# A change to a kernel

A Trainium2 kernel in raw Bass. Each change is traced through the code before it is run; then its result is given, and at the end why.

## The inputs

From the reference program:

~~~python
kernel_name = 'mk_vit_tower_cls_d1_tok_img768_r4_6757f8'
~~~

The reference program's inputs, by name, type and shape:

~~~text
x: float32 [64, 3, 96, 96]
cls_tok: float32 [1, 1, 192]
L0_tok_W: float32 [192, 768]
L0_tok_b: float32 [192]
L0_tok_pos: float32 [1, 36, 192]
L0_attn_time_maa_x: float32 [1, 1, 192]
L0_attn_time_maa_w: float32 [1, 1, 192]
L0_attn_time_maa_k: float32 [1, 1, 192]
L0_attn_time_maa_v: float32 [1, 1, 192]
L0_attn_time_maa_r: float32 [1, 1, 192]
L0_attn_time_maa_g: float32 [1, 1, 192]
L0_attn_maa_w1: float32 [192, 160]
L0_attn_maa_w2: float32 [5, 32, 192]
L0_attn_time_decay: float32 [1, 1, 192]
L0_attn_decay_w1: float32 [192, 64]
L0_attn_decay_w2: float32 [64, 192]
L0_attn_lucid_temp: float32 [1, 12, 1, 1]
L0_attn_Wr: float32 [192, 192]
L0_attn_Wk: float32 [192, 192]
L0_attn_Wv: float32 [192, 192]
L0_attn_Wg: float32 [192, 192]
L0_attn_Wo: float32 [192, 192]
L0_attn_ln_w: float32 [192]
L0_attn_ln_b: float32 [192]
L0_ffn_w_fc: float32 [768, 192]
L0_ffn_b_fc: float32 [768]
L0_ffn_w_proj: float32 [192, 768]
L0_ffn_b_proj: float32 [192]
L0_ffn_alpha_e: float32 [3]
L0_ffn_alpha_r: float32 [3]
~~~

## The kernel

This version passes the check below. Parts that the changes do not touch are left out, as marked.

~~~python
from contextlib import ExitStack
import numpy as np
import concourse.bass as bass
from concourse import mybir
from concourse.alu_op_type import AluOpType as ALU
F32 = mybir.dt.float32
U32 = mybir.dt.uint32
ACT = mybir.ActivationFunctionType
B, CH, IMG, PATCH, D = 64, 3, 96, 16, 192
HP = IMG // PATCH
NPT = HP * HP
T = NPT + 1
MID = T // 2
H, K = 12, 16
HD = D // 2
FK = CH * PATCH * PATCH // 128
NB = 8
NC = B // NB
TC = NB * T
PC = NB * NPT
PP = NB // 2
TP = 64
Q = HD // 32
NMIX, MR = 5, 32
DDEC = 64
HT = H * T
NSYS = 128
NG = B // 2 * H // NSYS
GR = 2 * NSYS
W = T + K
# ... lines 31 to 38 left out
V_TOKB, V_CLS, V_MAA, V_TD, V_LNW, V_LNB, V_PAR, V_POS = 0, 2, 4, 16, 18, 20, 22, 24
V_N = V_POS + 2 * NPT
def group_chunk(g):
    return -(-(NSYS * (g + 1)) // (H * PP)) - 1
def pieces(first, n):
    a = first % GR
    m = min(n, GR - a)
    return [(a, 0, m)] + ([(0, m, n - m)] if m < n else [])
def bands(m):
# ... lines 48 to 59 stand in the diff
    for k in range(T - 1):
        n = len(bands(T - 1 - k))
        out += [(k, "outer", b) for b in range(n)] + [(k, "subtract", b) for b in range(min(n, 2))]
        out += [(k + 1, "recip", 0)] + [(k, "subtract", b) for b in range(2, n)]
# ... lines 64 to 78 stand in the diff
    def add(self, key, read):
        self.index[key] = len(self.tasks)
        self.tasks.append(read)
    def slot(self, key):
        return self.index[key] % self.slots
# ... lines 84 to 88 left out
def vit_tower(nc, patches, chan, wtok, w1, w2a, w2b, dw1, dw2, wkvrg, wo, wfc, bfc, wproj, bproj, alphas,
# ... lines 90 to 94 left out
    with ctx:
        def sem(name):
            return ctx.enter_context(nc.semaphore(name))
        def sb(name, shape, dt=F32, where=ctx):
            return where.enter_context(nc.sbuf_tensor(name, shape, dt))
# ... lines 100 to 110 left out
        tri_s = sb("tri_s", [128, T], U32)
# ... lines 112 to 119 left out
        sysm = sb("sysm", [NSYS, 2, 2, T, W])
        nrm = sb("nrm", [NSYS, 2, T])
        rdiag = sb("rdiag", [NSYS, 2, 2, T])
        outer = sb("outer", [NSYS, 2880])
        outer_b = sb("outer_b", [NSYS, 2 * (T - 1) * K])
# ... lines 125 to 154 left out
        at = sa("at", [128, PP, HT])
# ... lines 156 to 191 left out
        bank = [ctx.enter_context(nc.psum_tensor(f"bank{i}", [128, 1024], F32)) for i in range(4)]
        def pair_of(i):
            return bank[i][:, :].rearrange("p (h c) -> p h c", h=2)
        chan_loaded, wtok_loaded, w_loaded = sem("chan_loaded"), sem("wtok_loaded"), sem("w_loaded")
        memset_done, prep_done, temp_act, temp_ready = sem("memset_done"), sem("prep_done"), sem("temp_act"), sem("temp_ready")
        pat_loaded, h_ready, h_spilled = sem("pat_loaded"), sem("h_ready"), sem("h_spilled")
        xc_ready, sq_ready, rstd_log, rstd_ready = sem("xc_ready"), sem("sq_ready"), sem("rstd_log"), sem("rstd_ready")
        xn_ready, nbr_ready, dx_ready, xxx_ready = sem("xn_ready"), sem("nbr_ready"), sem("dx_ready"), sem("xxx_ready")
        m_ready, prod_ready, xs_ready = sem("m_ready"), sem("prod_ready"), sem("xs_ready")
        dect_ready, ew_ready, cs_ready = sem("dect_ready"), sem("ew_ready"), sem("cs_ready")
        cdiff_ready, clip_ready, e_ready = sem("cdiff_ready"), sem("clip_ready"), sem("e_ready")
        k_ready, r_ready, v_ready = sem("k_ready"), sem("r_ready"), sem("v_ready")
        th_ready, gate_ready, gate_spilled = sem("th_ready"), sem("gate_ready"), sem("gate_spilled")
        decayed_ready, f_ready = sem("decayed_ready"), sem("f_ready")
        at_ready, at_spilled = sem("at_ready"), sem("at_spilled")
# ... lines 207 to 214 stand in the diff
        c1_made, c2_made = sem("c1_made"), sem("c2_made")
        y_ready, yT_ready, yc_ready, sqc_ready, rsc_log, rsc_ready = (sem("y_ready"), sem("yT_ready"), sem("yc_ready"),
                                                                      sem("sqc_ready"), sem("rsc_log"), sem("rsc_ready"))
        yn_ready, affine_ready, z_ready = sem("yn_ready"), sem("affine_ready"), sem("z_ready")
        h1_ready, hc_ready, sq2_ready, rs2_log, rs2_ready = (sem("h1_ready"), sem("hc_ready"), sem("sq2_ready"),
                                                             sem("rs2_log"), sem("rs2_ready"))
# ... lines 221 to 233 stand in the diff
            return next((g for g in range(NG) if group_chunk(g) == c3), None)
        def mix_count(c, n):
            return NMIX * c + n + 1
        def heads_count(c, p, q):
            return Q * (PP * c + p) + q + 1
        ring1, ring2, aux = Ring(1), Ring(2), Ring(2)
        for i in range(NC + 2):
            c1, c2, c3 = iteration(i)
# ... lines 242 to 254 left out
            if c3 is not None:
                for p in range(PP):
                    for q in range(Q):
                        aux.add(("heads", c3, p, q), (at_ready, heads_count(c3, p, q)))
                g = completed(c3)
                if g is not None:
# ... lines 261 to 270 stand in the diff
                    ringc2.add(("wo", d2), (h1_ready, d2 + 1))
                if d3 is not None:
                    ringc2.add(("fc", d3, 0), (hact_ready, FC // 2 * d3 + 1))
                if d1 is not None:
                    ringc1.add(("yT", d1), (yT_ready, d1 + 1))
                if d2 is not None:
# ... lines 277 to 279 left out
                if d1 is not None:
                    ringc1.add(("gmean", d1), (yc_ready, d1 + 1))
                if d2 is not None:
                    ringc2.add(("lvar", d2), (rs2_log, d2 + 1))
                if d3 is not None:
                    ringc2.add(("fc", d3, 2), (hact_ready, FC // 2 * d3 + 3))
                if d1 is not None:
# ... lines 287 to 311 stand in the diff
            eng.wait_ge(aux_made, aux.made(("heads", NC - 1, PP - 1, Q - 1)))
            eng.wait_ge(decayed_ready, 4 * NC)
            eng.wait_ge(at_ready, Q * PP * NC)
            eng.wait_ge(r_ready, NC)
            eng.wait_ge(e_ready, 4 * NC)
            eng.wait_ge(clip_ready, 2 * NC)
            eng.wait_ge(gate_ready, NC)
            eng.wait_ge(h_spilled, 16 * NC)
            eng.wait_ge(gate_spilled, 16 * NC)
            eng.wait_ge(at_spilled, 32 * NC)
# ... lines 322 to 327 left out
        def _(sp):
# ... lines 329 to 336 left out
            for i in range(NC + 2):
                c1, c2, c3 = iteration(i)
# ... lines 339 to 347 left out
                if c3 is not None:
                    sp.wait_ge(at_ready, Q * PP * (c3 + 1))
                    for b2 in range(2):
                        sp.dma_start(at_dram[c3, b2], at[TP * b2:TP * b2 + T, :, :].rearrange("p a t -> p (a t)")
                                     ).then_inc(at_spilled, 16)
            phase_a_over(sp)
            for dst, src in ((wfc_s[:, :, :], wfc), (wpr_s[:, :, :], wproj), (bfc_s[:, :], bfc), (bpr_s[:, :], bproj),
# ... lines 355 to 362 stand in the diff
                        for b2 in range(2):
                            sp.dma_start(atc[TP * b2:TP * b2 + T, :, 0:HT],
                                         at_dram[d1, b2].rearrange("p (a t) -> p a t", a=PP)).then_inc(at_loaded, 16)
# ... lines 366 to 371 left out
                    if d3 is not None:
                        sp.wait_ge(osb_ready, d3 + 1)
                        for n, t0, nt in tokens(d3):
                            sp.dma_start(out[TC * d3 + t0:TC * d3 + t0 + nt, :], osb[0:nt, n, :]).then_inc(out_stored, 16)
            sp.wait_ge(out_stored, 16 * NC * len(tokens(0)))
        @block.tensor
        def _(pe):
# ... lines 379 to 382 left out
            r1 = pair_of(0)
# ... lines 384 to 486 left out
            for i in range(NC + 2):
                c1, c2, c3 = iteration(i)
# ... lines 489 to 551 left out
            def solution(g):
                for j in range(NTV // 2):
                    o = c1slot(("solution", g, j))
                    if j == 0:
                        pe.wait_ge(xpose_ready, g + 1)
                    for n in range(8):
                        last = nc.tensor.transpose(o[:, n // 4, 128 * (n % 4):128 * (n % 4 + 1)],
                                                   xpose[:, 8 * j + n, :, :].rearrange("p b t -> p (b t)"), ident_s[:, :])
                    last.then_inc(c1_made, 1)
            def apply_a(c):
# ... lines 562 to 564 left out
                for p in range(PP):
                    for b2 in range(2):
                        rows = slice(TP * b2, TP * b2 + T)
# ... lines 568 to 606 left out
            def ffn_out(c):
                o = c2slot(("proj", c))
                pe.wait_ge(hact_ready, FC // 2 * (c + 1))
                for n, t0, nt in tokens(c):
                    dst = o[0:nt, n // 2, D * (n % 2):D * (n % 2 + 1)]
                    for f in range(FC):
                        mm(dst, hact[:, f, t0:t0 + nt], wpr_s[:, f, :], f == 0, False)
                    for half in range(2):
# ... lines 615 to 624 stand in the diff
                    if d3 is not None:
                        ffn_in(d3, 0)
                    if d1 is not None:
                        turn_y(d1)
                    if d2 is not None:
# ... lines 630 to 643 left out
        def _(act):
            r1, a = pair_of(0), nc.scalar.activation
# ... lines 646 to 704 left out
            def decay_factors(c, e):
# ... lines 706 to 709 left out
                src, scale = ((ew, 1.0), (ew, -1.0), (cs, -1.0), (cs, 1.0))[e]
# ... lines 711 to 721 left out
            def copy_r(c):
# ... lines 723 to 725 left out
                for par in range(2):
                    last = nc.scalar.activation(rpar[:, par], slot2(("r", c))[0:HD, :, 0:TC], ACT.Copy,
                                                scale=chan_s[:, V_PAR + par:V_PAR + par + 1])
                last.then_inc(r_ready, 1)
            def copy_matrices(c, p):
                first = H * (PP * c + p)
# ... lines 732 to 765 left out
            def prepare(g):
                act.wait_ge(prep_dve, 6 * g + 1)
                a(nrm[:, :, :], nrm[:, :, :], ACT.Sqrt).then_inc(prep_act, 1)
                act.wait_ge(prep_dve, 6 * g + 4)
                act.wait_ge(temp_ready, 1)
                a(sysm[:, g % 2, :, :, 0:T], sysm[:, g % 2, :, :, 0:T], ACT.Exp, scale=temp[:, g:g + 1]).then_inc(prep_act, 1)
            def solution_out(g):
                wait_solved(act, g)
                if g > 0:
                    act.wait_ge(c1_made, ringc1.made(("solution", g - 1, NTV // 2 - 1)))
                else:
                    act.wait_ge(c_memset, 1)
                for b2 in range(2):
                    last = nc.scalar.copy(xpose[:, :, b2, 0:T], sysm[:, g % 2, b2, :, T:W].rearrange("p t k -> p k t"))
                last.then_inc(xpose_ready, 1)
            def solution_in(g):
                for j in range(NTV // 2):
                    act.wait_ge(c1_made, ringc1.made(("solution", g, j)))
                    for n in range(2):
                        k0 = 8 * j + 4 * n
                        last = nc.scalar.copy(pv[:, g, :, k0:k0 + 4].rearrange("p s k -> p k s"),
                                              pair_of(1)[:, n, :].rearrange("p (k s) -> p k s", k=4))
                    last.then_inc(pv_ready, 1)
            for i in range(NC + 2):
                c1, c2, c3 = iteration(i)
                if c3 is not None:
                    copy_matrices(c3, 0)
# ... lines 793 to 799 stand in the diff
                if c3 is not None:
                    copy_matrices(c3, 1)
                if c1 is not None:
# ... lines 803 to 820 left out
                g = None if c3 is None else completed(c3)
                if g is not None and g < 2:
                    fill(g)
# ... lines 824 to 830 stand in the diff
                if c > 0:
                    act.wait_ge(c1_made, ringc1.made(("yT", c - 1)))
                nc.scalar.copy(ysb[:, :, :].rearrange("p (n m) d -> p n (m d)", n=2), c1p[:, :, 0:2 * D]
                               ).then_inc(y_ready, 1)
            def copy_yT(c):
                act.wait_ge(c1_made, ringc1.made(("yT", c)))
# ... lines 837 to 842 left out
            def square_y(c):
                act.wait_ge(yc_ready, c + 1)
                if c > 0:
                    act.wait_ge(c1_made, ringc1.made(("gvar", c - 1)))
# ... lines 847 to 866 left out
            def inverse_std_h(c):
# ... lines 868 to 874 left out
                a(rs2[:, :], rs2[:, :], ACT.Exp, scale=-0.5).then_inc(rs2_ready, 1)
            def gelu(c, j):
# ... lines 877 to 881 left out
                for n in range(2):
                    f = 2 * j + n
# ... lines 884 to 895 stand in the diff
                    if d1 is not None:
                        copy_yT(d1)
                    if d2 is not None:
                        square_h(d2)
                    if d3 is not None:
# ... lines 901 to 911 left out
        def _(pool):
            tt = nc.gpsimd.tensor_tensor
# ... lines 914 to 925 left out
            def mixed(c, n):
                pool.wait_ge(prod_ready, mix_count(c, n))
                slot = (NMIX * c + n) % 2
# ... lines 929 to 958 left out
            def decayed(c, e):
                pool.wait_ge(e_ready, 4 * c + e + 1)
                if e == 0:
                    pool.wait_ge(k_ready, c + 1)
                    pool.wait_ge(r_ready, c + 1)
                    if c > 0:
                        pool.wait_ge(aux_made, aux.made(("heads", c - 1, PP - 1, Q - 1)))
                f = ex[:, e % 2]
                if e % 2 == 0:
                    f2 = f.unsqueeze(1).broadcast_to([HD, 2, 2, TC])
                    last = tt(re[:, e // 2], rpar[:, :, :, :], f2, ALU.mult)
# ... lines 970 to 1017 stand in the diff
            nc.gpsimd.memset(ones_s[:, :], 1.0).then_inc(c_memset, 1)
            def gated(c):
                pool.wait_ge(affine_ready, c + 1)
                pool.wait_ge(gate_loaded, 16 * (c + 1))
# ... lines 1022 to 1033 stand in the diff
            r1 = pair_of(0)
            def slot2(key):
                return pair_of(1 + ring2.slot(key))
# ... lines 1037 to 1039 left out
            for half in range(2):
                ts(posb[:, half, :], chan_s[:, V_POS + NPT * half:V_POS + NPT * (half + 1)],
                   chan_s[:, V_TOKB + half:V_TOKB + half + 1], None, ALU.add).then_inc(prep_done, 1)
# ... lines 1043 to 1086 left out
            def product(c, n):
                key, m = ("mix", c, n), MIXES[n]
                dve.wait_ge(ring2_made, ring2.made(key))
                count = mix_count(c, n)
                if count > 2:
                    dve.wait_ge(xs_ready, count - 2)
# ... lines 1093 to 1105 left out
            def clip(c):
                for n, x in enumerate((ew, cs)):
                    dve.wait_ge(cdiff_ready, 3 * c + 2 + n)
                    ts(x[:, :, :], x[:, :, :], -60.0, 60.0, ALU.max, ALU.min).then_inc(clip_ready, 1)
            def gated(c):
# ... lines 1111 to 1126 stand in the diff
            def prepare(g):
                m = sysm[:, g % 2, :, :, 0:T]
                n0 = 6 * g
                dve.wait_ge(sys_filled, NFILL * (g + 1))
                ts(nrm[:, :, :], diagonal(g), 1e-24, None, ALU.max).then_inc(prep_dve, 1)
                dve.wait_ge(prep_act, 2 * g + 1)
                nc.vector.reciprocal(nrm[:, :, :], nrm[:, :, :]).then_inc(prep_dve, 1)
                dve.wait_ge(prep_dve, n0 + 2)
                rows = nrm[:, :, :].unsqueeze(3).broadcast_to([NSYS, 2, T, T])
                cols = nrm[:, :, :].unsqueeze(2).broadcast_to([NSYS, 2, T, T])
                tt(m, m, rows, ALU.mult).then_inc(prep_dve, 1)
                dve.wait_ge(prep_dve, n0 + 3)
                tt(m, m, cols, ALU.mult).then_inc(prep_dve, 1)
                dve.wait_ge(prep_act, 2 * g + 2)
                ts(m, m, float(np.exp(-20.0)), float(np.exp(20.0)), ALU.max, ALU.min).then_inc(prep_dve, 1)
                dve.wait_ge(prep_dve, n0 + 5)
# ... lines 1143 to 1201 stand in the diff
                    embedded(c1)
                    if c1 == 0:
                        dve.wait_ge(w_loaded, 16 * 12)
                        ts(wo_s[:, :, :], wo_s[:, :, :], 0.5, None, ALU.mult).then_inc(prep_done, 1)
                        dve.wait_ge(temp_act, 3)
                        ts(lucid_s[:, :], lucid_s[:, :], 0.0, None, ALU.max).then_inc(prep_done, 1)
                        dve.wait_ge(prep_done, 4)
                        tt(temp[:, :], lucid_s[:, :], tmp3[:, 0, :], ALU.add).then_inc(temp_ready, 1)
# ... lines 1210 to 1255 stand in the diff
            tt(aij[:, :], alph_s[:, 0:1], alph_s[:, 1:2], ALU.mult).then_inc(prep_done, 1)
            dve.wait_ge(prep_done, 5)
            ts(adin[:, :], din_s[:, :], aij[:, 0:1], None, ALU.mult).then_inc(ffn_prep, 1)
# ... lines 1259 to 1262 left out
            tt(wpr_s[:, 0:2, :], wpr_s[:, 0:2, :], c1p[:, :, 0:D], ALU.mult).then_inc(ffn_prep, 1)
# ... lines 1264 to 1268 left out
            tt(bpr_s[:, :], bpr_s[:, :], c1p[0:1, 1, 0:D], ALU.mult).then_inc(ffn_prep, 1)
            def centre_y(c):
                dve.wait_ge(c1_made, ringc1.made(("gmean", c)))
                if c > 0:
                    dve.wait_ge(z_ready, c)
                dve.wait_ge(yT_ready, c + 1)
                tt(yc[:, :, :], yT[:, :, :], c1p[0:HD, :, 0:TC], ALU.subtract).then_inc(yc_ready, 1)
            def normalise_y(c):
                dve.wait_ge(rsc_ready, c + 1)
                tt(yc[:, :, :], yc[:, :, :], rsc[:, :, :], ALU.mult).then_inc(yn_ready, 1)
            def residual(c):
                dve.wait_ge(c2_made, ringc2.made(("wo", c)))
                dve.wait_ge(hin_loaded, 16 * (c + 1))
                if c > 1:
                    dve.wait_ge(c2_made, ringc2.made(("proj", c - 2)))
                tt(h1[:, c % 2], hin[:, :, :], c2p[ringc2.slot(("wo", c))][0:HD, :, 0:TC], ALU.add).then_inc(h1_ready, 1)
            def centre_h(c):
                dve.wait_ge(c2_made, ringc2.made(("lmean", c)))
                if c > 0:
                    dve.wait_ge(sq2_ready, c)
                dve.wait_ge(h1_ready, c + 1)
                tt(hc[:, :, :], h1[:, c % 2], c2p[ringc2.slot(("lmean", c))][0:HD, 0:1, 0:TC].broadcast_to([HD, 2, TC]),
                   ALU.subtract).then_inc(hc_ready, 1)
            def normalise_h(c):
                dve.wait_ge(rs2_ready, c + 1)
                if c > 1:
                    dve.wait_ge(c2_made, ringc2.made(("fc", c - 2, FC // 2 - 1)))
                tt(hn[:, c % 2], hc[:, :, :], rs2[:, :].unsqueeze(1).broadcast_to([HD, 2, TC]), ALU.mult
                   ).then_inc(hn_ready, 1)
            def copy_out(c):
                dve.wait_ge(c2_made, ringc2.made(("proj", c)))
                if c > 0:
                    dve.wait_ge(out_stored, 16 * 3 * c)
                src = c2p[ringc2.slot(("proj", c))]
# ... lines 1303 to 1338 stand in the diff
    a = {k: np.asarray(v) for k, v in inputs.items()}
    def halves(v):
        v = v.reshape(v.shape[:-1] + (2, HD))
        return np.moveaxis(v, -1, 0)
    def rows(w):
# ... lines 1344 to 1351 left out
    heads = np.arange(HD) // K
# ... lines 1353 to 1383 left out
~~~

## The check

Each version is built for the chip and then run in the instruction-level simulator with its race detector on. The run must end, and the outputs must be finite and agree with the reference within bounds. A version can fail by a data race, a semaphore race, a deadlock, NaN or inf, wrong values, a read of memory that it has not written, or a refusal by the build. The simulator fills memory that was never written with NaN and refuses most reads of bytes that still belong to an earlier tile.

## Change 1, to the kernel above

~~~diff
--- before.py
+++ after.py
@@ -48,12 +48,14 @@
     n = 3 if m >= 24 else 2 if m >= 10 else 1
     cuts = [m * j // n for j in range(n + 1)]
     return list(zip(cuts[:-1], cuts[1:]))
-def cuts(n, work):
-    total, done, out = sum(work), 0, [0]
+def cuts(shares, work):
+    total, done, share, out = sum(work), 0, 0, [0]
+    ends = [sum(shares[:n + 1]) * total / sum(shares) for n in range(len(shares))]
     for i, w in enumerate(work):
         done += w
-        while len(out) <= n and done * n >= total * len(out):
+        while len(out) <= len(shares) and done >= ends[len(out) - 1] - w / 2:
             out.append(i + 1)
+    out[-1:] = [len(work)] if len(out) == len(shares) + 1 else [out[-1]] + [len(work)] * (len(shares) + 1 - len(out))
     return out
 def pivot_steps():
     out = [(0, "recip", 0), (0, "scale", 0)]
@@ -64,15 +66,25 @@
         if k + 1 < T - 1:
             out += [(k + 1, "scale", 0)]
     return out
-STEPS = pivot_steps()
-STEP_AT = {step: n for n, step in enumerate(STEPS)}
-def step_work(k, kind, band):
+DVE_COLS = (8, 8, 8)
+def back_steps():
+    return [(T, "rows", 0)] + [(k, kind, 0) for k in range(T - 1, 0, -1) for kind in ("back_outer", "back_subtract")]
+def dve_work(g, k, kind, band):
+    c = DVE_COLS[g]
     if kind in ("recip", "scale"):
         return 100
+    if kind == "rows":
+        return 70 + 2 * T * c
+    if kind in ("back_outer", "back_subtract"):
+        return 120 + 2 * k * c
     r0, r1 = bands(T - 1 - k)[band]
-    return 70 + 2 * (r1 - r0) * (W - k - 1 - r0)
-STEP_WORK = [step_work(*step) for step in STEPS]
-BACK_WORK = [k for k in range(T - 1, 0, -1)]
+    return 70 + 2 * (r1 - r0) * (T + c - k - 1 - r0)
+DVE_STEPS = [pivot_steps() + (back_steps() if c else []) for c in DVE_COLS]
+STEP_AT = [{step: n for n, step in enumerate(steps)} for steps in DVE_STEPS]
+DVE_WORK = [[dve_work(g, *step) for step in steps] for g, steps in enumerate(DVE_STEPS)]
+POOL_STEPS = [(k, kind, 0) for k in range(T - 1) for kind in ("outer", "subtract")] + back_steps()
+POOL_WORK = [200 + (T if kind == "rows" else T - 1 - k if kind in ("outer", "subtract") else k) * 36
+             for k, kind, _ in POOL_STEPS]
 class Ring:
     def __init__(self, slots):
         self.slots, self.tasks, self.index = slots, [], {}
@@ -207,8 +219,8 @@
         ring1_made, ring2_made, aux_made = sem("ring1_made"), sem("ring2_made"), sem("aux_made")
         sys_filled = sem("sys_filled")
         prep_dve, prep_act = sem("prep_dve"), sem("prep_act")
-        elim_step = sem("elim_step")
-        back_step = sem("back_step")
+        dve_step = sem("dve_step")
+        pool_step = sem("pool_step")
         xpose_ready, pv_ready = sem("xpose_ready"), sem("pv_ready")
         ffnw_loaded, c_memset, ffn_made, ffn_prep = sem("ffnw_loaded"), sem("c_memset"), sem("ffn_made"), sem("ffn_prep")
         at_loaded, gate_loaded, hin_loaded = sem("at_loaded"), sem("gate_loaded"), sem("hin_loaded")
@@ -221,13 +233,44 @@
         hn_ready, hact_ready, osb_ready, out_stored = sem("hn_ready"), sem("hact_ready"), sem("osb_ready"), sem("out_stored")
         NTG, NTV = -(-T // 4), K // 4
         NFILL = NTG + NTV
-        SLOTS = 12
-        SOLVE_AT = {0: (5, 3 * SLOTS, 3 * SLOTS), 1: (8, 2 * SLOTS, 5 * SLOTS // 2)}
-        SEGMENTS = ((0, 2), (2, 5), (5, 8))
-        def c_iterations(segment):
-            first, end = SEGMENTS[segment]
-            for j in range(first, end + 2):
-                yield tuple(j - d if first <= j - d < end else None for d in range(3))
+        DVE_SHARES = ((4,) + 4 * (4,) + (3,) + 3 * (4,) + (3, 4, 3, 4) + 3 * (4,) + (3, 4) + 3 * (4,) + (30,), 21 * (6,))
+        SLOTS, POOL_SLOTS, C_SLOTS = 21, 7, 7
+        DVE_PLACES = ((5 * SLOTS, 8 * SLOTS - 1), (8 * SLOTS, 11 * SLOTS), (11 * SLOTS, 15 * SLOTS - 6))
+        POOL_PACE, POOL_LAG = (4500, 12000), 1
+        def dve_plan():
+            plan = {}
+            for g, (first, end) in enumerate(DVE_PLACES):
+                c = cuts([DVE_SHARES[place >= SLOTS * (NC + 2)][place % SLOTS] for place in range(first, end)], DVE_WORK[g])
+                for n in range(end - first):
+                    plan.setdefault(first + n, []).append((g, c[n], c[n + 1]))
+            return plan
+        def pool_plan(plan):
+            given = {(g, n): place for place, parts in plan.items() for g, n0, n1 in parts for n in range(n0, n1)}
+            todo = [(g, n) for g in range(NG) if DVE_COLS[g] < K for n in range(len(POOL_STEPS))]
+            out, place = {}, 0
+            while todo:
+                work = 0
+                while todo and work < POOL_PACE[place >= POOL_SLOTS * (NC + 2)]:
+                    g, n = todo[0]
+                    k, kind, _ = POOL_STEPS[n]
+                    needed = {"outer": (k, "scale", 0), "rows": (T - 1, "recip", 0)}.get(kind)
+                    if needed and given[g, STEP_AT[g][needed]] * POOL_SLOTS > (place - POOL_LAG) * SLOTS:
+                        break
+                    parts = out.setdefault(place, [])
+                    if parts and parts[-1][0] == g:
+                        parts[-1] = (g, parts[-1][1], n + 1)
+                    else:
+                        parts.append((g, n, n + 1))
+                    work += POOL_WORK[n]
+                    todo.pop(0)
+                place += 1
+            return out
+        dve_parts = dve_plan()
+        pool_parts = pool_plan(dve_parts)
+        def c_iteration(j):
+            return tuple(j - d if 0 <= j - d < NC else None for d in range(3))
+        def group_needed(c):
+            return next((g for g in range(NG) if NSYS * g // (H * PP) == c), None)
         def iteration(i):
             return (i if i < NC else None, i - 1 if 0 <= i - 1 < NC else None, i - 2 if 0 <= i - 2 < NC else None)
         def completed(c3):
@@ -261,10 +304,12 @@
                     for j in range(NFILL):
                         aux.add(("fill", g, j), (sys_filled, NFILL * g + j + 1))
         ringc1, ringc2 = Ring(1), Ring(3)
-        for seg in range(len(SEGMENTS)):
-            for j in range(NTV // 2):
-                ringc1.add(("solution", seg, j), (pv_ready, NTV // 2 * seg + j + 1))
-            for d1, d2, d3 in c_iterations(seg):
+        for i in range(NC + 2):
+                d1, d2, d3 = c_iteration(i)
+                g = None if d1 is None else group_needed(d1)
+                if g is not None:
+                    for j in range(NTV // 2):
+                        ringc1.add(("solution", g, j), (pv_ready, NTV // 2 * g + j + 1))
                 if d1 is not None:
                     ringc1.add(("y", d1), (y_ready, d1 + 1))
                 if d2 is not None:
@@ -287,25 +332,16 @@
                     ringc1.add(("gvar", d1), (rsc_log, d1 + 1))
                 if d3 is not None:
                     ringc2.add(("proj", d3), (osb_ready, d3 + 1))
-        elim_at = {}
-        count = 0
-        for g in range(NG):
-            elim_at[g, "start"] = count
-            count += len(STEPS) + 1
-            elim_at[g, "scaled"] = count
-            if g == NG - 1:
-                count += 2 * (T - 1)
-                elim_at[g, "solved"] = count
-        back_at = {g: 2 * (T - 1) * (g + 1) for g in range(NG - 1)}
+        dve_at = [sum(len(steps) for steps in DVE_STEPS[:g]) for g in range(NG + 1)]
+        pool_at = [sum(len(POOL_STEPS) for c in DVE_COLS[:g] if c < K) for g in range(NG + 1)]
         def wait_free(eng, ring, key):
             read = ring.before(key)
             if read is not None:
                 eng.wait_ge(*read)
         def wait_solved(eng, g):
-            if g < NG - 1:
-                eng.wait_ge(back_step, back_at[g])
-            else:
-                eng.wait_ge(elim_step, elim_at[g, "solved"])
+            eng.wait_ge(dve_step, dve_at[g + 1])
+            if DVE_COLS[g] < K:
+                eng.wait_ge(pool_step, pool_at[g + 1])
         def phase_a_over(eng):
             eng.wait_ge(ring1_made, len(ring1.tasks))
             eng.wait_ge(ring2_made, len(ring2.tasks))
@@ -355,8 +391,8 @@
                              (alph_s[:, :], alphas), (din_s[:, :], din), (hout_s[:, :], hout)):
                 sp.dma_start(dst, src).then_inc(ffnw_loaded, 16)
             sp.wait_ge(c_memset, 1)
-            for seg in range(len(SEGMENTS)):
-                for d1, d2, d3 in c_iterations(seg):
+            for i in range(NC + 2):
+                    d1, d2, d3 = c_iteration(i)
                     if d1 is not None:
                         if d1 > 0:
                             sp.wait_ge(c1_made, ringc1.made(("y", d1 - 1)))
@@ -615,10 +651,11 @@
                         mm(dst[:, HD * half:HD * (half + 1)], h1[:, c % 2, half, t0:t0 + nt], ident_s[0:HD, 0:HD], False, False)
                     last = mm(dst, ones_s[:, 0:nt], bpr_s[:, :], False, True)
                 last.then_inc(c2_made, 1)
-            for seg in range(len(SEGMENTS)):
-                solution(seg)
-                for d1, d2, d3 in c_iterations(seg):
+            for i in range(NC + 2):
+                    d1, d2, d3 = c_iteration(i)
                     if d1 is not None:
+                        if group_needed(d1) is not None:
+                            solution(group_needed(d1))
                         apply_a(d1)
                     if d2 is not None:
                         attention_out(d2)
@@ -793,7 +830,7 @@
                 if c1 is not None:
                     square(c1)
                 for g in range(NG - 1):
-                    if i == SOLVE_AT[g][0]:
+                    if i == DVE_PLACES[g][0] // SLOTS:
                         prepare(g)
                 if c2 is not None:
                     decay_tanh(c2)
@@ -824,7 +861,6 @@
             phase_a_over(act)
             solution_out(0)
             fill(2)
-            prepare(2)
             c1p, c2p = pair_of(1), (pair_of(0), pair_of(2), pair_of(3))
             def copy_y(c):
                 act.wait_ge(c1_made, ringc1.made(("y", c)))
@@ -884,12 +920,16 @@
                     last = a(hact[:, f, :], c2p[ringc2.slot(("fc", c, j))][:, n, 0:TC], ACT.Gelu_apprx_tanh,
                              bias=bfc_s[:, f:f + 1])
                 last.then_inc(hact_ready, 1)
-            for seg in range(len(SEGMENTS)):
-                if seg > 0:
-                    solution_out(seg)
-                solution_in(seg)
-                for d1, d2, d3 in c_iterations(seg):
+            for i in range(NC + 2):
+                    d1, d2, d3 = c_iteration(i)
+                    if NC + 2 + i == DVE_PLACES[2][0] // SLOTS:
+                        prepare(2)
                     if d1 is not None:
+                        g = group_needed(d1)
+                        if g is not None:
+                            if g > 0:
+                                solution_out(g)
+                            solution_in(g)
                         copy_y(d1)
                     if d3 is not None:
                         gelu(d3, 0)
@@ -970,48 +1010,59 @@
                 else:
                     last = tt(ke[:, e // 2, :, 0:TC], kp[:, :, 0:TC], f, ALU.mult)
                 last.then_inc(decayed_ready, 1)
-            def back_substitute(g, k_from, k_to):
-                m = sysm[:, g % 2]
-                step = 2 * (T - 1) * g + 2 * (T - 1 - k_from)
-                if k_from == T - 1:
-                    pool.wait_ge(elim_step, elim_at[g, "scaled"])
-                for k in range(k_from, k_to, -1):
-                    if step > 0:
-                        pool.wait_ge(back_step, step)
-                    o = outer_b[:, 0:2 * k * K].rearrange("p (b i c) -> p b i c", b=2, c=K)
-                    u = m[:, :, k, 0:k].unsqueeze(3).broadcast_to([NSYS, 2, k, K])
-                    x = m[:, :, k, T:W].unsqueeze(2).broadcast_to([NSYS, 2, k, K])
-                    tt(o, u, x, ALU.mult).then_inc(back_step, 1)
-                    pool.wait_ge(back_step, step + 1)
-                    v = m[:, :, 0:k, T:W]
-                    tt(v, v, o, ALU.subtract).then_inc(back_step, 1)
-                    step += 2
-            def back_part(g, part, n):
-                b = cuts(n, BACK_WORK)
-                back_substitute(g, T - 1 - b[part], T - 1 - b[part + 1])
-            def back_0(i, slot):
-                if i == 8:
-                    back_part(0, slot, 12)
+            def pool_solve(g, first, end):
+                c = DVE_COLS[g]
+                if c == K:
+                    return
+                m, n0 = sysm[:, g % 2], pool_at[g]
+                for n in range(first, end):
+                    k, kind, _ = POOL_STEPS[n]
+                    if kind == "outer":
+                        pool.wait_ge(dve_step, dve_at[g] + STEP_AT[g][k, "scale", 0] + 1)
+                    if n0 + n > 0:
+                        pool.wait_ge(pool_step, n0 + n)
+                    v, rows = m[:, :, :, T + c:W], slice(k + 1, T) if kind in ("outer", "subtract") else slice(0, k)
+                    if kind == "rows":
+                        pool.wait_ge(dve_step, dve_at[g] + STEP_AT[g][T - 1, "recip", 0] + 1)
+                        tt(v, v, rdiag[:, g % 2].unsqueeze(3).broadcast_to([NSYS, 2, T, K - c]), ALU.mult
+                           ).then_inc(pool_step, 1)
+                        continue
+                    count = rows.stop - rows.start
+                    o = outer_b[:, 0:2 * count * (K - c)].rearrange("p (b i c) -> p b i c", b=2, c=K - c)
+                    if kind in ("outer", "back_outer"):
+                        u = m[:, :, rows, k] if kind == "outer" else m[:, :, k, rows]
+                        tt(o, u.unsqueeze(3).broadcast_to([NSYS, 2, count, K - c]),
+                           v[:, :, k].unsqueeze(2).broadcast_to([NSYS, 2, count, K - c]), ALU.mult).then_inc(pool_step, 1)
+                    else:
+                        tt(v[:, :, rows], v[:, :, rows], o, ALU.subtract).then_inc(pool_step, 1)
+            def solve(i, slot):
+                for part in pool_parts.get(POOL_SLOTS * i + slot, ()):
+                    pool_solve(*part)
             for i in range(NC + 2):
                 c1, c2, c3 = iteration(i)
                 if c2 is not None:
                     mixed(c2, 0)
                     mixed(c2, 1)
-                    back_0(i, 0)
+                solve(i, 0)
+                solve(i, 1)
+                if c2 is not None:
                     mixed(c2, 2)
-                    back_0(i, 1)
+                solve(i, 2)
                 if c1 is not None:
                     neighbours(c1)
                 if c2 is not None:
                     mixed(c2, 3)
-                    back_0(i, 2)
+                solve(i, 3)
+                if c2 is not None:
                     decay_sums(c2)
+                solve(i, 4)
+                if c2 is not None:
                     mixed(c2, 4)
-                    back_0(i, 3)
+                solve(i, 5)
+                if c2 is not None:
                     for e in range(4):
                         decayed(c2, e)
-            for part in range(4, 12):
-                back_part(0, part, 12)
+                solve(i, 6)
             phase_a_over(pool)
             nc.gpsimd.memset(xpose[:, :, :, :], 0.0)
             nc.gpsimd.memset(atc[:, :, :], 0.0)
@@ -1022,12 +1073,13 @@
                 if c > 1:
                     pool.wait_ge(c2_made, ringc2.made(("wo", c - 2)))
                 tt(z[:, c % 2], yc[:, :, :], gin[:, :, :], ALU.mult).then_inc(z_ready, 1)
-            for seg in range(len(SEGMENTS)):
-                for n, (d1, _, _) in enumerate(c_iterations(seg)):
-                    if seg == 0:
-                        back_part(1, n, 4)
-                    if d1 is not None:
-                        gated(d1)
+            for i in range(NC + 2):
+                for slot in range(POOL_SLOTS // 2):
+                    solve(NC + 2 + i, slot)
+                if c_iteration(i)[0] is not None:
+                    gated(i)
+                for slot in range(POOL_SLOTS // 2, POOL_SLOTS):
+                    solve(NC + 2 + i, slot)
         @block.vector
         def _(dve):
             tt, ts, stt = nc.vector.tensor_tensor, nc.vector.tensor_scalar, nc.vector.scalar_tensor_tensor
@@ -1111,16 +1163,18 @@
                 dve.wait_ge(th_ready, c + 1)
                 stt(out=gate[:, :, :], in0=th[:, :, :], scalar=1.0, in1=slot2(("g", c))[0:HD, :, 0:TC], op0=ALU.add,
                     op1=ALU.mult).then_inc(gate_ready, 1)
-            def backward_half(c, p):
+            def backward_half(i, c, p, slot):
                 for q in range(Q):
-                    key = ("heads", c, p, q)
-                    dve.wait_ge(f_ready, heads_count(c, p, q))
-                    s = aux.slot(key)
-                    nc.vector.copy_predicated(
-                        at[:, p, :].rearrange("p (a h t) -> p a h t", a=2, t=T)[:, :, 2 * q:2 * q + 2, :],
-                        tri_s[:, :].unsqueeze(1).unsqueeze(1).broadcast_to([128, 2, 2, T]),
-                        bank[3][:, 512 * s + 8 * T:512 * s + 12 * T].rearrange("p (a h t) -> p a h t", a=2, t=T)
-                        ).then_inc(at_ready, 1)
+                    if c is not None:
+                        key = ("heads", c, p, q)
+                        dve.wait_ge(f_ready, heads_count(c, p, q))
+                        s = aux.slot(key)
+                        nc.vector.copy_predicated(
+                            at[:, p, :].rearrange("p (a h t) -> p a h t", a=2, t=T)[:, :, 2 * q:2 * q + 2, :],
+                            tri_s[:, :].unsqueeze(1).unsqueeze(1).broadcast_to([128, 2, 2, T]),
+                            bank[3][:, 512 * s + 8 * T:512 * s + 12 * T].rearrange("p (a h t) -> p a h t", a=2, t=T)
+                            ).then_inc(at_ready, 1)
+                    solve(i, slot + q)
             def diagonal(g):
                 flat = sysm[:, g % 2].rearrange("p b i j -> p b (i j)")
                 return flat[:, :, 0:(T - 1) * (W + 1) + 1:W + 1]
@@ -1143,59 +1197,52 @@
                 ts(diagonal(g), diagonal(g), 1.0, None, ALU.add).then_inc(prep_dve, 1)
                 dve.wait_ge(prep_dve, n0 + 6)
             def eliminate(g, first, end):
-                m, rd, n0 = sysm[:, g % 2], rdiag[:, g % 2], elim_at[g, "start"]
-                for k, kind, band in STEPS[first:end]:
+                m, rd, n0, c = sysm[:, g % 2], rdiag[:, g % 2], dve_at[g], DVE_COLS[g]
+                at, v = STEP_AT[g], m[:, :, :, T:T + c]
+                def after(k, kind, band=0):
+                    dve.wait_ge(dve_step, n0 + at[k, kind, band] + 1)
+                for k, kind, band in DVE_STEPS[g][first:end]:
                     rest = T - 1 - k
                     if kind == "recip":
                         if k > 0:
-                            dve.wait_ge(elim_step, n0 + STEP_AT[k - 1, "subtract", 0] + 1)
-                        nc.vector.reciprocal(rd[:, :, k:k + 1], m[:, :, k, k:k + 1]).then_inc(elim_step, 1)
-                        continue
-                    if kind == "scale":
-                        dve.wait_ge(elim_step, n0 + STEP_AT[k, "recip", 0] + 1)
+                            after(k - 1, "subtract")
+                        nc.vector.reciprocal(rd[:, :, k:k + 1], m[:, :, k, k:k + 1]).then_inc(dve_step, 1)
+                    elif kind == "scale":
+                        after(k, "recip")
                         tt(m[:, :, k + 1:T, k], m[:, :, k, k + 1:T], rd[:, :, k:k + 1].broadcast_to([NSYS, 2, rest]),
-                           ALU.mult).then_inc(elim_step, 1)
-                        continue
-                    used = sum(2 * (b1 - b0) * (W - k - 1 - b0) for b0, b1 in bands(rest)[:band])
-                    r0, r1_ = bands(rest)[band]
-                    rows, cols = r1_ - r0, W - (k + 1 + r0)
-                    o = outer[:, used:used + 2 * rows * cols].rearrange("p (b i j) -> p b i j", b=2, j=cols)
-                    if kind == "outer":
-                        dve.wait_ge(elim_step, n0 + STEP_AT[k, "scale", 0] + 1)
-                        tt(o, m[:, :, k + 1 + r0:k + 1 + r1_, k].unsqueeze(3).broadcast_to([NSYS, 2, rows, cols]),
-                           m[:, :, k, k + 1 + r0:W].unsqueeze(2).broadcast_to([NSYS, 2, rows, cols]), ALU.mult
-                           ).then_inc(elim_step, 1)
+                           ALU.mult).then_inc(dve_step, 1)
+                    elif kind == "rows":
+                        after(T - 1, "recip")
+                        tt(v, v, rd.unsqueeze(3).broadcast_to([NSYS, 2, T, c]), ALU.mult).then_inc(dve_step, 1)
+                    elif kind in ("back_outer", "back_subtract"):
+                        o = outer[:, 0:2 * k * c].rearrange("p (b i c) -> p b i c", b=2, c=c)
+                        if kind == "back_outer":
+                            after(*((k + 1, "back_subtract") if k < T - 1 else (T, "rows")))
+                            tt(o, m[:, :, k, 0:k].unsqueeze(3).broadcast_to([NSYS, 2, k, c]),
+                               v[:, :, k].unsqueeze(2).broadcast_to([NSYS, 2, k, c]), ALU.mult).then_inc(dve_step, 1)
+                        else:
+                            after(k, "back_outer")
+                            tt(v[:, :, 0:k], v[:, :, 0:k], o, ALU.subtract).then_inc(dve_step, 1)
                     else:
-                        dve.wait_ge(elim_step, n0 + STEP_AT[k, "outer", band] + 1)
-                        a_ = m[:, :, k + 1 + r0:k + 1 + r1_, k + 1 + r0:W]
-                        tt(a_, a_, o, ALU.subtract).then_inc(elim_step, 1)
-            def scale_rows(g):
-                v = sysm[:, g % 2, :, :, T:W]
-                dve.wait_ge(elim_step, elim_at[g, "scaled"] - 1)
-                tt(v, v, rdiag[:, g % 2].unsqueeze(3).broadcast_to([NSYS, 2, T, K]), ALU.mult).then_inc(elim_step, 1)
-            def back_substitute(g, k_from, k_to):
-                m = sysm[:, g % 2]
-                n = elim_at[g, "scaled"] + 2 * (T - 1 - k_from)
-                for k in range(k_from, k_to, -1):
-                    dve.wait_ge(elim_step, n)
-                    o = outer[:, 0:2 * k * K].rearrange("p (b i c) -> p b i c", b=2, c=K)
-                    u = m[:, :, k, 0:k].unsqueeze(3).broadcast_to([NSYS, 2, k, K])
-                    x = m[:, :, k, T:W].unsqueeze(2).broadcast_to([NSYS, 2, k, K])
-                    tt(o, u, x, ALU.mult).then_inc(elim_step, 1)
-                    dve.wait_ge(elim_step, n + 1)
-                    v = m[:, :, 0:k, T:W]
-                    tt(v, v, o, ALU.subtract).then_inc(elim_step, 1)
-                    n += 2
+                        end_ = T + c
+                        used = sum(2 * (b1 - b0) * (end_ - k - 1 - b0) for b0, b1 in bands(rest)[:band])
+                        r0, r1_ = bands(rest)[band]
+                        rows, cols = r1_ - r0, end_ - (k + 1 + r0)
+                        o = outer[:, used:used + 2 * rows * cols].rearrange("p (b i j) -> p b i j", b=2, j=cols)
+                        if kind == "outer":
+                            after(k, "scale")
+                            tt(o, m[:, :, k + 1 + r0:k + 1 + r1_, k].unsqueeze(3).broadcast_to([NSYS, 2, rows, cols]),
+                               m[:, :, k, k + 1 + r0:end_].unsqueeze(2).broadcast_to([NSYS, 2, rows, cols]), ALU.mult
+                               ).then_inc(dve_step, 1)
+                        else:
+                            after(k, "outer", band)
+                            a_ = m[:, :, k + 1 + r0:k + 1 + r1_, k + 1 + r0:end_]
+                            tt(a_, a_, o, ALU.subtract).then_inc(dve_step, 1)
             def solve(i, slot):
-                for g, (i0, n_parts, total) in SOLVE_AT.items():
-                    part = SLOTS * (i - i0) + slot
-                    if 0 <= part < n_parts:
-                        if part == 0:
-                            prepare(g)
-                        b = cuts(total, STEP_WORK)
-                        eliminate(g, b[part], b[part + 1])
-                        if part == total - 1:
-                            scale_rows(g)
+                for g, first, end in dve_parts.get(SLOTS * i + slot, ()):
+                    if first == 0:
+                        prepare(g)
+                    eliminate(g, first, end)
             for i in range(NC + 2):
                 c1, c2, c3 = iteration(i)
                 if c1 is not None:
@@ -1210,46 +1257,36 @@
                 if c2 is not None:
                     product(c2, 0)
                     product(c2, 1)
-                if c3 is not None:
-                    backward_half(c3, 0)
+                solve(i, 0)
+                backward_half(i, c3, 0, 1)
                 if c1 is not None:
                     centre(c1)
-                solve(i, 0)
+                solve(i, 4)
                 if c2 is not None:
                     product(c2, 2)
-                solve(i, 1)
-                if c3 is not None:
-                    backward_half(c3, 1)
-                solve(i, 2)
+                solve(i, 5)
+                backward_half(i, c3, 1, 6)
                 if c1 is not None:
                     normalised(c1)
-                solve(i, 3)
+                solve(i, 9)
                 if c2 is not None:
                     product(c2, 3)
-                solve(i, 4)
+                solve(i, 10)
                 if c1 is not None:
                     difference(c1)
-                solve(i, 5)
+                solve(i, 11)
                 if c2 is not None:
                     scan(c2)
-                solve(i, 6)
-                if c3 is not None:
-                    backward_half(c3, 2)
-                solve(i, 7)
+                solve(i, 12)
+                backward_half(i, c3, 2, 13)
                 if c2 is not None:
                     gated(c2)
                     product(c2, 4)
-                solve(i, 8)
+                solve(i, 16)
                 if c2 is not None:
                     clip(c2)
-                solve(i, 9)
-                if c3 is not None:
-                    backward_half(c3, 3)
-                solve(i, 10)
-                solve(i, 11)
-            rest = cuts(SOLVE_AT[1][2], STEP_WORK)[SOLVE_AT[1][1]]
-            eliminate(1, rest, len(STEPS))
-            scale_rows(1)
+                backward_half(i, c3, 3, 17)
+                solve(i, 20)
             c1p, c2p = pair_of(1), (pair_of(0), pair_of(2), pair_of(3))
             phase_a_over(dve)
             dve.wait_ge(ffnw_loaded, 16 * 7)
@@ -1303,36 +1340,29 @@
                 for n, _, nt in tokens(c):
                     last = nc.vector.tensor_copy(osb[0:nt, n, :], src[0:nt, n // 2, D * (n % 2):D * (n % 2 + 1)])
                 last.then_inc(osb_ready, 1)
-            prepare(NG - 1)
-            def last_group(seg, slot):
-                if seg == 0:
-                    b = cuts(4 * 6, STEP_WORK)
-                    eliminate(NG - 1, b[slot], b[slot + 1])
-                    if slot == 4 * 6 - 1:
-                        scale_rows(NG - 1)
-                elif seg == 1:
-                    b = cuts(5 * 6, BACK_WORK)
-                    back_substitute(NG - 1, T - 1 - b[slot], T - 1 - b[slot + 1])
-            for seg in range(len(SEGMENTS)):
-                for n, (d1, d2, d3) in enumerate(c_iterations(seg)):
-                    last_group(seg, 6 * n)
-                    if d2 is not None:
-                        residual(d2)
-                    last_group(seg, 6 * n + 1)
-                    if d2 is not None:
-                        centre_h(d2)
-                    last_group(seg, 6 * n + 2)
-                    if d1 is not None:
-                        centre_y(d1)
-                    last_group(seg, 6 * n + 3)
-                    if d2 is not None:
-                        normalise_h(d2)
-                    last_group(seg, 6 * n + 4)
-                    if d1 is not None:
-                        normalise_y(d1)
-                    last_group(seg, 6 * n + 5)
-                    if d3 is not None:
-                        copy_out(d3)
+            for i in range(NC + 2):
+                d1, d2, d3 = c_iteration(i)
+                def steps(slot):
+                    for n in range(SLOTS * slot // 6, SLOTS * (slot + 1) // 6):
+                        solve(NC + 2 + i, n)
+                steps(0)
+                if d2 is not None:
+                    residual(d2)
+                steps(1)
+                if d2 is not None:
+                    centre_h(d2)
+                steps(2)
+                if d1 is not None:
+                    centre_y(d1)
+                steps(3)
+                if d2 is not None:
+                    normalise_h(d2)
+                steps(4)
+                if d1 is not None:
+                    normalise_y(d1)
+                steps(5)
+                if d3 is not None:
+                    copy_out(d3)
 def kernel(**inputs):
     import concourse.bacc as bacc
     from concourse.bass_utils import run_bass_kernel_spmd as run
~~~

### Trace

1. Inventory of the diff, in its order.
   - `cuts` now takes shares.
   - `DVE_COLS`, `back_steps`, `DVE_STEPS` and `POOL_STEPS` split the K=16 right-hand columns 8/8 between Vector and Pool.
   - `elim_step`/`back_step` become `dve_step`/`pool_step`.
   - `DVE_PLACES`, `dve_plan` and `pool_plan` replace `SOLVE_AT`, and `c_iteration` replaces the segments.
   - The `ringc1` order, `wait_solved`, and the SP and PE phase C loops change.
   - ACT calls `prepare(g)` at `DVE_PLACES[g][0] // SLOTS`; `prepare(2)` moves into phase C.
   - Pool gets `pool_solve` on `sysm` columns T+8:W with `outer_b`.
   - Vector gets a `backward_half` with solve slots inside it, a new `eliminate`, and new positions for `solve`.

2. Constants: T=37, W=53, H=12, PP=4, NC=8, Q=96//32=3, NG=3. `group_chunk` gives 2, 5, 7. `group_needed` gives groups 0, 1, 2 at chunks 0, 2, 5, matching the old segments.

3. `cuts`: can a place repeat `first == 0` and call `prepare` twice? `out.append(i + 1)` is at least 1, so only n=0 has first=0. The last entry is forced to `len(work)`. Each step appears exactly once.

4. Step counts. Bands: 13 sizes of 3, 14 of 2 and 9 of 1, giving 76. The pivot list has 37 recip + 36 scale + 152 = 225 steps, and the back list 1+72=73. `dve_at` = 0, 298, 596, 894. `POOL_STEPS` has 72+73=145, so `pool_at` = 0, 145, 290, 435. Each step issues one increment, so the totals agree with `wait_solved`.

5. Scratch. Vector `outer` at k=0: bands of 12 rows by 44, 32 and 20 columns, times 2, is 2304, under 2880. Back: 2*36*8=576. Pool `outer_b`: 576, under 2*36*16=1152. All fit.

6. Vector against Pool in `sysm`. Vector writes columns up to T+8, Pool T+8 to W; they are disjoint. Pool reads column k below the pivot, the scaled multipliers, after `STEP_AT[g][k, "scale", 0] + 1`. Do later Vector steps rewrite them? Subtract k touches only columns from k+1, and column k is final after scale k. Its back pass reads row k at columns below T, which are final by `(T - 1, "recip")`, and `rows` waits for that. Pool's own steps each wait for the previous count, so the Trainium skill's "GPSIMD Engine Reference" warning about consecutive Pool instructions is met.

7. Pool placement of group 0. Its final recip is near 73% of group 0's shares, about place 146, so the back pass opens near Pool place 50. About 64000 units at 4500 each end near place 65, before 70. Group 0 therefore seems to finish before `phase_a_over(pool)`, and `solution_out(0)` is not left waiting for work behind `gated(0)`.

8. Vector's new order at i=5 (c1=5, c2=4, c3=3). `DVE_PLACES[0]` starts at 5*21=105, so slot 0 of i=5 carries group 0 with first=0. The new sequence is `product(c2, 0)`, `product(c2, 1)`, `solve(i, 0)`, `backward_half(i, c3, 0, 1)`, `centre(c1)`. The old sequence had `backward_half(c3, 0)` and `centre(c1)` before `solve(i, 0)`. So `prepare(0)` now comes in front of both.

9. What does `prepare(0)` wait for on Vector? `dve.wait_ge(sys_filled, NFILL * (g + 1))` is fed by `fill(0)`, which ACT issues at the end of i=4 (c3=2). That closes. Then one increment takes `prep_dve` to 1, and `dve.wait_ge(prep_act, 2 * g + 1)` needs `prep_act` at 1. Only ACT's `prepare(0)` makes that increment.

10. Where does ACT issue it? At i=5 the order is `copy_matrices(c3, 0)`, left-out lines, `square(c1)`, then `if i == DVE_PLACES[g][0] // SLOTS: prepare(g)`. Its condition is 105//21=5, so the iteration matches. Can ACT get there while Vector stands at `prep_act` ≥ 1?

11. First route: `square(5)`. Its body is left out. The semaphores are declared in the chain `xc_ready, sq_ready, rstd_log, rstd_ready`, and the printed phase C analogue `square_y` begins with `act.wait_ge(yc_ready, c + 1)`, fed by Vector's `centre_y`. The same chain for `square(5)` needs `xc_ready` from `centre(5)`, which Vector issues only after `prepare(0)` returns. On that reading ACT stops before `prepare(0)`, and Vector inside it.

12. Second route: `copy_matrices(3, 0)`. The printed aux ring has 2 slots and adds `("heads", c3, p, q)` with reader `(at_ready, heads_count(c3, p, q))`. For p=0 there are three q. The task at q=2 reuses q=0's slot, so `ring.before` gives `at_ready` ≥ heads_count(3,0,0) = 3*(4*3+0)+0+1 = 37. That increment comes from `copy_predicated` in `backward_half(5, 3, 0, 1)`, now after `prepare(0)`. PE then cannot make heads (3,0,2), and ACT cannot copy its matrices if it waits for them, as its name and `f_ready` imply. `at_ready` stays at 36, the total of chunks 0 to 2.

13. Could the order between queues rescue this? The skill's PSUM page states that the ScalarE and VectorE queues are strict FIFO, and a wait holds its own stream. ACT cannot pass `square(5)` to reach `prepare(0)`, and Vector cannot pass `prep_act` to reach `centre(5)`. The cycle does not depend on timing.

14. Group 1 starts at 168=8*21, slot 0 of i=8. There c1 is None, so the first route is absent, but c3=6 and the second route repeats. Group 2 starts at 231, C iteration 1; ACT issues `prepare(2)` first in that iteration, and Vector issues it in `steps(0)` before `residual`. Neither gets that far.

15. Weighing. Column split, counts and scratch hold. The fault met first is the move of `solve(i, 0)` ahead of `backward_half` and `centre`: at i=5 Vector waits for `prep_act` 1 while ACT, behind `copy_matrices(3, 0)` and `square(5)`, waits for Vector. The bodies of those two ACT helpers are left out, so some doubt remains, but two separate dependencies point the same way. The forecast is a deadlock at the first `prepare`.

Verdict before the run: it deadlocks (chance of passing: 8 in 100).

### Result

The version deadlocked.

~~~text
DeadlockException: Deadlock detected!
simulate(): machine quiescent with 56 timeline(s) still parked — deadlock:
  core 0 I-109: parked on SemWait { wait: SyncWait { sync_type: semaphore, id: 131, ant_name: Some("gate_ready"), wait_mode: sem_ge_imm, wait_value: Some(5), wait_reg: None }, receive_overhead_ns: 0 }
  core 0 I-1183: parked on SemWait { wait: SyncWait { sync_type: semaphore, id: 135, ant_name: Some("at_ready"), wait_mode: sem_ge_imm, wait_value: Some(37), wait_reg: None }, receive_overhead_ns: 29 }
  core 0 I-4197: parked on SemWait { wait: SyncWait { sync_type: semaphore, id: 139, ant_name: Some("aux_made"), wait_mode: sem_ge_imm, wait_value: Some(53), wait_reg: None }, receive_overhead_ns: 8 }
[cut]
~~~

## Trying a fix

Step 12 found it: `at_ready` ≥ 37 is its increment; `aux_made` 53 is 36 heads, 14 fills, three heads of chunk 3; `gate_ready` 5 is Vector's unreached `gated(4)`. The list is cut. Step 14 covers group 1. Starting both groups at slot 4 restores the old order.

~~~diff
--- before.py
+++ after.py
@@ -236,5 +236,5 @@
         DVE_SHARES = ((4,) + 4 * (4,) + (3,) + 3 * (4,) + (3, 4, 3, 4) + 3 * (4,) + (3, 4) + 3 * (4,) + (30,), 21 * (6,))
         SLOTS, POOL_SLOTS, C_SLOTS = 21, 7, 7
-        DVE_PLACES = ((5 * SLOTS, 8 * SLOTS - 1), (8 * SLOTS, 11 * SLOTS), (11 * SLOTS, 15 * SLOTS - 6))
+        DVE_PLACES = ((5 * SLOTS + 4, 8 * SLOTS - 1), (8 * SLOTS + 4, 11 * SLOTS), (11 * SLOTS, 15 * SLOTS - 6))
         POOL_PACE, POOL_LAG = (4500, 12000), 1
         def dve_plan():
~~~

Slot 4 follows `backward_half(i, c3, 0, 1)` and `centre(c1)`, and ACT still prepares in iterations 5 and 8. The plans shift: group 0's last reciprocal falls near Vector place 151, group 1's near 219. Pool should finish them by about places 67 and 81, before the limits 72 and 86 set by `gated(0)` and `gated(2)`. Group 2 keeps its Vector places. An untested race or cycle in phase C is the remaining risk. Chance of passing: 85 in 100.

The patched version passed the check.

The run confirms that starting groups 0 and 1 at slot 4 cures the fault and that the check finds no second one; the patched version was not run on a chip. ACT's order and the column split stay. Given up are Vector's slots 0 to 3 in iterations 5 and 8, which now hold no elimination steps. The forecast Pool places 67 and 81 were estimates, which a pass does not confirm.

## Why change 1 failed

The deciding rule is that a wait holds everything behind it on its engine. The Trainium skill's PSUM page calls the ScalarE and VectorE queues strict FIFO, so a chip would hang too (not run). Before the change, Vector ran `backward_half(c3, 0)` and `centre(c1)` before `solve(i, 0)`, which protected ACT's late `prepare`.

The trace in hindsight. The forecast was right. Steps 8 to 10 found the moved order, and step 12 decided it with the value that the message shows.

Step 7 is false in "about place 146". Pivot work is about 84200 of 114800, or 73% of 62 nearly equal places, which puts the last recip near place 150 and opens Pool's back pass near 51. Its conclusion stands.

Step 10 is false in "left-out lines". The printed code puts `square(c1)` directly after `copy_matrices(c3, 0)`.

Step 11 rested on the left-out body of `square`, inferred from `square_y`. Step 12 inferred the waits in `copy_matrices`. `aux_made` 53 supports step 12, while the result does not settle step 11. The cut list names no engine and shows no `prep_act` wait: that Vector stands in `prepare(0)` is read from the printed code, and that ACT stands in `copy_matrices(3, 0)`, whose body is left out, is inferred from the value 53. Step 14's repeat for group 1 is removed in the patched version by the same edited line, which starts that group at slot 4 too.

To carry over. When a change moves one engine's half of a semaphore handshake earlier in its loop, check what the partner engine must finish before its own half. Look there for any wait, a ring-slot wait included and also one reached through a third engine, that only the moved engine's later instructions can meet.
